# A change to a kernel

A Trainium2 kernel in raw Bass for eight cores. Each change is traced through the code before it is run; then its result is given, and at the end why.

## The inputs

From the reference program:

~~~python
kernel_name = 'mk_prb_d2_jaxref_r8_9e3bfd'
~~~

The reference program's inputs, by name, type and shape, before any split over the cores:

~~~text
L0_attn_x: float32 [2, 1024, 512]
L0_attn_Wq: float32 [512, 16, 32]
L0_attn_bq: float32 [16, 32]
L0_attn_Wk: float32 [512, 16, 8]
L0_attn_bk: float32 [16, 8]
L0_attn_Wv: float32 [512, 16, 8]
L0_attn_bv: float32 [16, 8]
L0_ffn_W: float32 [512, 512]
L0_ffn_b: float32 [512]
L0_ffn_A: float32 [64, 512]
L0_ffn_B: float32 [512, 64]
L0_ffn_gate_w: float32 [4, 512]
L0_ffn_gate_b: float32 [4]
L1_attn_wq: float32 [512, 512]
L1_attn_wk: float32 [512, 512]
L1_attn_wv: float32 [512, 512]
L1_attn_wo: float32 [512, 512]
L1_ffn_A: float32 [4, 16, 512]
L1_ffn_B: float32 [4, 512, 16]
L1_ffn_Wr: float32 [4, 512]
~~~

## The kernel

This version passes the check below. Parts that the changes do not touch are left out, as marked.

~~~python
from contextlib import ExitStack
import concourse.bass as bass
import concourse.mybir as mybir
import numpy as np
F32 = mybir.dt.float32
F32R = mybir.dt.float32r
BF16 = mybir.dt.bfloat16
ALU = mybir.AluOpType
ACT = mybir.ActivationFunctionType
AX = mybir.AxisListType
CORES = 8
P = 128
EMB = 512
CH = EMB // P
BATCH, SEQ = 2, 1024
SHARE = CORES // BATCH
T = SEQ // P
OWN = (0, T // 2)
NQT = len(OWN)
QS = NQT * P
HEADS = 32
HD = EMB // HEADS
HKV = HEADS // 4
REP = HEADS // HKV
NQ = HD * HKV
# ... lines 26 to 29 left out
NEXP, LORA_R = 4, 16
R1 = NEXP * LORA_R
LORA_SCALE = 16.0 / LORA_R ** 0.5
EPS = 1e-5
SM_SCALE = 1.0 / HD ** 0.5
# ... lines 35 to 45 stand in the diff
PIECES = [(h, qt, kh) for qt, kh in ((0, 0), (1, 0), (1, 1)) for h in range(HG)]
SECOND = 2 * HG
def others_before(kb):
    return kb % (T // 2) - (kb % (T // 2) > OWN[0])
def first_query(kb):
    return kb // (T // 2) * P + (0 if kb in OWN else others_before(kb) * P // (SHARE - 1) // 2 * 2)
def masked_to(kb):
    return kb // (T // 2) * P + (P if kb in OWN else min(P, ((others_before(kb) + 1) * P + 1) // (SHARE - 1) + 1))
def after(eng, sem, n):
    if n > 0:
        eng.wait_ge(sem, n)
# ... lines 57 to 64 stand in the diff
    return 16 * 2 * (1 + sum(buffer_of(n) == buffer_of(job) for n in range(job)))
def attention_plan():
    ahead = [("S", u, n) for qt in range(NQT) for u in range(NSTK) for n in range(qt * HG, (qt + 1) * HG)][:EARLY]
    queue = [("S", u, n) for u in range(GROUPS) for n in range(len(PIECES)) if ("S", u, n) not in ahead]
    for u in range(GROUPS):
        at = queue.index(("S", u, len(PIECES) - 1)) + 1
# ... lines 71 to 74 left out
    for x in range(GROUPS * T):
        u, kb = divmod(x, T)
# ... lines 77 to 96 left out
DONE_C = CH - 1
# ... lines 98 to 102 left out
S_RING, X_RING, P_RING = 3, 2, 4
TAIL = S_AT[("TURN", 0)]
def s_bank(k):
    return k % S_RING if k < TAIL else 0
EARLY_AT = (0, 5, EARLY - 5)
SECOND_EARLY = 2
def build(nc, x_d, wq0_d, w0r_d, biases_d, wff_d, lb0_d, wq_d, wk_d, wv_d, wo_d, w1m_d, lb1_d,
          cos_d, sin_d, mask_d, out_d):
    ctx = ExitStack()
    with ctx:
        def sb(name, shape, dt=F32):
# ... lines 114 to 121 stand in the diff
        lb0 = sb("lb0", [R0 + 1, EMB])
        lb1 = sb("lb1", [R1, EMB])
        biases = sb("biases", [P, 3 * NQ + NG0 + EMB])
        bias0, gate_b, raw_bq = biases[:, 0:3 * NQ], biases[:, 3 * NQ:3 * NQ + NG0], biases[:, 3 * NQ + NG0:]
        cos_t = sb("cos_t", [P, T, GF])
# ... lines 127 to 133 stand in the diff
        neg_half = sb("neg_half", [P, 1])
        lowest = sb("lowest", [P, NG0])
# ... lines 136 to 147 left out
        mx0, sm0, rc0 = sb("mx0", [P, HD]), sb("sm0", [P, HD]), sb("rc0", [P, HD])
        rmask = sb("rmask", [P, NG0 - 1])
        midm = sb("midm", [P, R0 + 1])
# ... lines 151 to 165 stand in the diff
            po_s = later.enter_context(nc.sbuf_tensor("po_s", [P, QS], F32))
            on = later.enter_context(nc.sbuf_tensor("on", [P, NQT, HEADS, HD], F32))
# ... lines 168 to 174 stand in the diff
            pass
        wq_p = [sb("wq_hi", [P, CH, EMB], F32R), sb("wq_lo", [P, CH, EMB], F32R)]
        with ExitStack() as early:
            w0_p = [early.enter_context(nc.sbuf_tensor(f"w0_{n}", [P, CH, W0], F32R)) for n in ("hi", "lo")]
            wff_p = [early.enter_context(nc.sbuf_tensor(f"wff_{n}", [P, CH, EMB], F32R)) for n in ("hi", "lo")]
# ... lines 180 to 187 stand in the diff
            on_p = [later.enter_context(nc.sbuf_tensor(f"on_{n}", [P, NQT, CH, P], F32R)) for n in ("hi", "lo")]
            midc_t = later.enter_context(nc.sbuf_tensor("midc_t", [R1, NQT, P], F32))
# ... lines 190 to 202 stand in the diff
        b_tr1, b_p1, b_p2, b_tr2, b_k, b_v, b_kt, b_own = (ps[:, n, :] for n in range(8))
        po = ps[:, 7, 0:QS]
        high_ps = ps[:, 3:7, :].bitcast(F32R)
        lg0, pmax = b_p1[:, 3 * NQ + R0:W0], b_p1[:, W0:W0 + NG0]
        sc_p = b_own[:, 0:HD * HD].rearrange("p (d e) -> p d e", d=HD)
# ... lines 208 to 210 left out
        names = """memz consts bias_in lb0_in wk_in wv_in wq_in wo_in tab_in stair_in
            wq_sum w0_r wff_r wk_r wv_r wq_r wq_ps wq_done wo_r wo_low stair_r
            stat1 agg1 var1 rstd1 nmr1 xn1_r t1_full xn1h_r t1_sub xn1l_r
# ... lines 214 to 222 stand in the diff
        wff_in = [sem(f"wff_in{c}") for c in range(CH)]
        w0_in = [sem(f"w0_in{c}") for c in range(CH)]
        x_in = [sem(f"x_in{t}") for t in range(T)]
        parts_out = [sem(f"parts_out{n}") for n in range(3)]
        first_in = [sem(f"first_in{n}") for n in range(NSTK)]
        tile1_in = [sem(f"tile1_in{n}") for n in range(NSTK)]
        second_in = [sem(f"second_in{n}") for n in range(NSTK)]
        shift_in = [sem(f"shift_in{n}") for n in range(NSTK)]
        x_t = x_d.rearrange("(t p) e -> t p e", p=P)
        rows = "(c p) e -> p c e"
        block = ctx.enter_context(nc.Block())
        @block.sync
        def _(sp):
            sp.dma_start(xs[:, 0, :], x_t[0]).then_inc(x_in[0], 16)
# ... lines 237 to 250 left out
            sp.wait_ge(S["wk_r"], 1 + CH)
            sp.dma_start(raws[0][:, :, :], wq_d.rearrange(rows, p=P)).then_inc(S["wq_in"], 16)
            sp.dma_start(xs[:, 4, :], x_t[4]).then_inc(x_in[4], 16)
            sp.dma_start(cos_t[:, :, :], cos_d.rearrange("(t p) d -> p t d", p=P)).then_inc(S["tab_in"], 16)
            sp.dma_start(sin_t[:, :, :], sin_d.rearrange("(t p) d -> p t d", p=P)).then_inc(S["tab_in"], 16)
            sp.dma_start(w1m[:, :, :], w1m_d.rearrange(rows, p=P)).then_inc(S["tab_in"], 16)
            sp.dma_start(lb1[:, :], lb1_d).then_inc(S["tab_in"], 16)
            sp.wait_ge(S["wv_r"], 1 + CH)
            sp.dma_start(stair_f[:, :], mask_d).then_inc(S["stair_in"], 16)
            for t in range(5, T):
                sp.dma_start(xs[:, t, :], x_t[t]).then_inc(x_in[t], 16)
            def write_parts(n):
                t, qk = JOBS[n]
                sp.wait_ge(S["low_r"], n + 1)
# ... lines 265 to 285 stand in the diff
                load_keys(u, 0, SEQ, first_in[u % NSTK])
# ... lines 287 to 295 stand in the diff
            for n in range(len(JOBS)):
                write_parts(n)
                if n == JOBS.index((T // 2 - 1, "k")):
                    written(n - 1, n)
                    sp.wait_ge(S["wq_r"], 1)
                    sp.wait_ge(S["wq_done"], CH)
# ... lines 302 to 307 stand in the diff
                    written(JOBS.index((OWN[1], "q")))
                    for u in range(SECOND_EARLY):
                        load_queries(u, P, QS, tile1_in[u])
            written(*range(len(JOBS) - 3, len(JOBS)))
# ... lines 312 to 315 left out
            for e in PLAN:
                if e[0] == "SHIFT":
# ... lines 318 to 321 left out
                    if e[1] == 1:
                        sp.wait_ge(S["v_full"], T)
                        sp.dma_start(wo_raw[:, :, :], wo_d.rearrange(rows, p=P)).then_inc(S["wo_in"], 16)
                elif e[0] == "X" and e[2] == T - 1 and e[1] + NSTK < GROUPS:
                    load_again(e[1] + NSTK)
            for i in range(NQT):
                sp.wait_ge(S["y_r"], i + 1)
                sp.dma_start(out_d[i * P:(i + 1) * P, :], outs[:, i, :]).then_inc(S["y_out"], 16)
            sp.wait_ge(S["y_out"], 16 * NQT)
        @block.gpsimd
        def _(pool):
# ... lines 333 to 338 stand in the diff
            g.memset(midm[:, R0:R0 + 1], 1.0).then_inc(S["consts"], 1)
            pool.wait_ge(S["memz"], 3)
            for m in (ident, identb):
                g.affine_select(out=m[:, :], in_=m[:, :], compare_op=ALU.not_equal, fill=1.0, base=0,
                                pattern=[[-1, P]], channel_multiplier=1).then_inc(S["consts"], 1)
            g.affine_select(out=below[:, :, :], in_=below[:, :, :], compare_op=ALU.is_ge, fill=1.0, base=0,
                            pattern=[[-1, NEXP], [1, NEXP]], channel_multiplier=0).then_inc(S["consts"], 1)
            pool.wait_ge(S["consts"], 6)
            def rstd_of(t, n):
                pool.wait_ge(S[f"var{n}"], t + 1)
                after(pool, S[f"xn{n}_r"], t - 1)
                slot = stat_slot(t, n)
# ... lines 351 to 371 stand in the diff
                h = HD // 2
                pool.wait_ge(S["qkv_r"], t + 1)
                after(pool, S["sc_r"], 2 * t)
                d = half * h
                g.tensor_tensor(prod_qk[:, d:d + h], q[:, d:d + h].unsqueeze(2).broadcast_to([P, h, HD, HKV]),
                                k.unsqueeze(1).broadcast_to([P, h, HD, HKV]), ALU.mult).then_inc(S["prod_r"], 1)
# ... lines 378 to 391 left out
            for t in range(T):
# ... lines 393 to 405 left out
                elif 2 <= t < T - 2:
                    rstd_of(t + 2, 1)
# ... lines 408 to 420 stand in the diff
                    pool.wait_ge(S["x_read"], n + 1)
                    diag = probs[:, n % P_RING, :, OWN.index(kb) * P:(OWN.index(kb) + 1) * P]
                    g.affine_select(out=diag, in_=diag, compare_op=ALU.is_ge, fill=0.0, base=0,
                                    pattern=[[0, HG], [1, P]], channel_multiplier=-1).then_inc(S["sel_r"], 1)
                elif e[1] == 2 and kb % 4 in (1, 2):
# ... lines 426 to 429 left out
        def _(pe):
            te = nc.tensor
            def project(bank, xt, w, done, between={}, stop=True):
                n = bank.shape[-1]
                pairs = [(c, 0, k) for c in range(CH) for k in range(2)] + [(c, 1, 0) for c in range(CH)]
                for i, (c, a, k) in enumerate(pairs):
# ... lines 436 to 439 left out
                    last = te.matmul(bank, xt[a][:, c, :], w[k][:, c, 0:n], start=(i == 0),
                                     stop=(stop and i == len(pairs) - 1))
                last.then_inc(S[done[0]], 1)
            def turn(bank, src, done):
                for c in range(CH):
                    last = te.matmul(bank[:, c * P:(c + 1) * P], src[:, c * P:(c + 1) * P], ident[:, :],
                                     start=(c == 0), stop=(c == CH - 1), is_transpose=True)
                last.then_inc(S[done], 1)
            def take_off(bank, negative, high, done):
                te.matmul(bank.rearrange("p (c n) -> p c n", c=CH), negative[:, :], high, start=False, stop=True,
                          skip_group_check=True).then_inc(S[done], 1)
# ... lines 451 to 464 left out
            def project_k(r, between={}):
                if r == 0:
                    pe.wait_ge(S["wk_r"], 1 + CH)
                pe.wait_ge(S["xn2h_r"], r + 1)
                if r == T - 1:
                    pe.wait_ge(S["x1_r"], T)
                else:
                    after(pe, S["roped_r"], JOBS.index((r - 1, "k")) + 1 if r else 0)
                project(b_own if r == T - 1 else b_k, xn2_pair(r), wk_p, ("k_full", "xn2l_r", r + 1), between)
            def project_v(r, between={}):
                if r == 0:
                    pe.wait_ge(S["wv_r"], 1 + CH)
                    pe.wait_ge(S["wq_done"], CH - 1)
                after(pe, S["v_r"], r)
                project(b_v, xn2_pair(r), wv_p, ("v_full", "xn2l_r", r + 1), between)
            def turn2(r):
                pe.wait_ge(S["xn2_r"], r + 1)
                after(pe, S["xn2l_r"], r)
                if r == 0:
                    pe.wait_ge(S["wv_r"], 1 + CH)
                if r - 1 in OWN:
                    pe.wait_ge(S["roped_r"], JOBS.index((r - 1, "q")) + 1)
                turn(b_tr2, xn2, "t2_full")
            def sub2(r):
                pe.wait_ge(S["xn2h_r"], r + 1)
                take_off(b_tr2, negr, xn2_pair(r)[0][:, :, :], "t2_sub")
            def bank_of(n):
                return b_tr2 if n == len(JOBS) - 1 else b_kt
            def turn_job(n):
                pe.wait_ge(S["roped_r"], n + 1)
                if n == len(JOBS) - 1:
                    pe.wait_ge(S["xn2l_r"], T)
                else:
# ... lines 498 to 506 stand in the diff
                def turn_mid():
                    pe.wait_ge(S["midm_r"], t + 1)
                    te.matmul(b_tr1[0:R0 + 1, 0:P], midm[:, :], ident[:, :], is_transpose=True, start=True,
                              stop=True).then_inc(S["tmid_full"], 1)
                after(pe, S["x1a_r"], t)
                if t == 0:
                    between = {2 * c: lambda c=c: pe.wait_ge(wff_low, c + 1) for c in range(CH)}
                    between[11] = turn_mid
                    pe.wait_ge(S["lb0_in"], 16)
                else:
# ... lines 517 to 524 stand in the diff
                pe.wait_ge(S["midt_r"], t + 1)
                te.matmul(b_p2, mid_t[:, :], lb0[:, :], start=False, stop=True).then_inc(S["p2_full"], 1)
                if t + 1 < T:
                    sub1(t + 1)
# ... lines 529 to 546 stand in the diff
                        pe.wait_ge(S["wq_r"], 1)
                        pe.wait_ge(S["wq_done"], CH)
                        pe.wait_ge(S["tab_in"], 16 * 4)
                    pe.wait_ge(S["xn2l_r"], r + 1)
                    project(b_tr2, xn2_p, wq_p, ("q_full", "xn2l_r", r + 1))
                    after(pe, S["low_r"], jobs[-1] + 1 if jobs else 0)
                    for c in range(CH):
                        for a in range(2):
# ... lines 555 to 561 stand in the diff
            for t in range(T):
                step(t)
            def s_free(e):
                after(pe, S["s_read"], S_AT[e] - S_RING + 1 if S_AT[e] < TAIL else S_AT[e])
                return ps[:, s_bank(S_AT[e]), :]
# ... lines 567 to 584 stand in the diff
            def scores(u, kb):
# ... lines 586 to 605 stand in the diff
                                         start=False, stop=True, skip_group_check=True)
                last.then_inc(S["x_full"], 1)
            def weighted(u, kb):
                n = X_AT[("X", u, kb)]
                if kb in OWN:
                    pe.wait_ge(S["sel_r"], u * NQT + OWN.index(kb) + 1)
                pe.wait_ge(S["x_read"], n + 1)
                if kb == 0:
# ... lines 614 to 620 stand in the diff
                pe.wait_ge(S["po_r"], u + 1)
                bank = s_free(("OUT", u))
                for i in range(NQT):
                    last = te.transpose(bank[:, i * P:(i + 1) * P], po_s[:, i * P:(i + 1) * P], ident[:, :])
                last.then_inc(S["s_full"], 1)
            def turn_done(i):
                if i == 0:
                    pe.wait_ge(S["mid1_r"], NQT)
                bank = s_free(("TURN", i))
# ... lines 630 to 632 left out
                te.matmul(bank[0:R1, DONE_C * P:(DONE_C + 1) * P], mid1[:, i, :], ident[:, :], start=False, stop=True,
                          is_transpose=True, skip_group_check=True).then_inc(S["s_full"], 1)
# ... lines 635 to 639 left out
            def project_done(i, n):
                bank = ps[:, 1 + i, :]
# ... lines 642 to 647 left out
                if n == 2 * DONE_C + 1:
                    pe.wait_ge(S["s_read"], S_AT[("TURN", i)] + 1)
# ... lines 650 to 652 left out
            def early_pieces(n):
                for _ in range(n):
                    score_piece(*next(early)[1:])
            def piece():
                early_pieces(1)
            q4, k5, k6, k7 = range(len(JOBS) - 4, len(JOBS))
            for name in ("midt_r", "qkv_r", "midm_r", "x1a_r"):
                pe.wait_ge(S[name], T)
# ... lines 661 to 675 stand in the diff
                pe.wait_ge(S[name], len(JOBS))
            pe.wait_ge(S["m_r"], NQT)
            pe.wait_ge(S["ones_r"], 2)
            early_pieces(EARLY - 13)
# ... lines 680 to 699 left out
            for i in range(NQT):
                last = te.matmul(last_c[:, i * P:(i + 1) * P], on[:, i].rearrange("p h d -> p (h d)")[:, DONE_C * P:], ident[:, :],
# ... lines 702 to 704 left out
            te.matmul(last_c.rearrange("p (i n) -> p i n", i=NQT), negr[:, :], on_p[0][:, :, DONE_C, :], start=False, stop=True,
                      skip_group_check=True).then_inc(S["tc_sub"], 1)
            for i in range(NQT):
                for k in range(2):
                    te.matmul(ps[:, 1 + i, :], on_p[0][:, i, DONE_C, :], wo_p[k][:, DONE_C, :], start=False, stop=False,
                              skip_group_check=True)
            pe.wait_ge(S["onl_r"], 1)
            for i in range(NQT):
                te.matmul(ps[:, 1 + i, :], on_p[1][:, i, DONE_C, :], wo_p[0][:, DONE_C, :], start=False, stop=True,
                          skip_group_check=True).then_inc(S["y_full"], 1)
        @block.scalar
        def _(act):
            sc = nc.scalar
# ... lines 718 to 723 left out
            def pair2(t, low):
# ... lines 725 to 732 left out
                sc.copy(flat(pair[low][:, :, :]), b_tr2).then_inc(S["xn2l_r" if low else "xn2h_r"], 1)
            def rank_columns(t):
# ... lines 735 to 737 left out
                for n, hi in enumerate(RANKS):
                    last = sc.activation(midm[:, lo:hi], b_p1[:, 3 * NQ + lo:3 * NQ + hi], ACT.Copy,
                                         scale=1.0 if n == 0 else rmask[:, n - 1:n])
                    lo = hi
                last.then_inc(S["midm_r"], 1)
            def normal(t, n):
                act.wait_ge(S[f"nmr{n}"], t + 1)
                after(act, S[f"t{n}_full"], t)
# ... lines 746 to 758 stand in the diff
                    sc.copy(flat(banks), flat(raw[:, :, :]))
                sc.copy(flat(pair[0][:, :, :]), flat(raw[:, :, :])).then_inc(S[done], 1)
            def high_of_wq(first):
                act.wait_ge(S["wq_in"], 16)
                for c in (first, first + 1):
                    after(act, S["wq_done"], c - 1 if first else 0)
                    sc.copy(high_ps[:, 2 + c % 2, :], raws[0][:, c, :]).then_inc(S["wq_ps"], 1)
            def values(t):
                act.wait_ge(S["v_full"], t + 1)
                sc.copy(vpad[:, t, :, 0:HD], b_v.rearrange("p (h d) -> p h d", d=HD)).then_inc(S["v_r"], 1)
# ... lines 769 to 773 left out
            def step(t):
                r = t - 2
                jobs = [n for n, (k, _) in enumerate(JOBS) if k == t - 3]
# ... lines 777 to 801 left out
                    exponentials0(t)
                if r - 1 in OWN:
# ... lines 804 to 811 stand in the diff
                    high_of(raws[0], wq_p, "wq_r", "wq_in", 16)
                    high_of_wq(2)
# ... lines 814 to 816 left out
                    rank_columns(t + 1)
                elif t + 1 < T:
# ... lines 819 to 825 stand in the diff
                    act.wait_ge(S["m_full"], i + 1)
                    after(act, S["mid1_r"], i)
                    sc.copy(m_s[:, :], b_kt[:, 0:R1 + NEXP]).then_inc(S["m_r"], 1)
            normal(0, 1)
            for c in range(CH):
                act.wait_ge(S["wq_sum"], c + 1)
                sc.copy(w0_p[0][:, c, :], raw0[:, c, :]).then_inc(S["w0_r"], 1)
# ... lines 833 to 843 left out
            for t in range(T):
                step(t)
                if t == 2:
                    act.wait_ge(S["stair_in"], 16)
                    sc.copy(stair[:, :], stair_f[:, :]).then_inc(S["stair_r"], 1)
            q4, k5, k6, k7 = range(len(JOBS) - 4, len(JOBS))
            normal(T - 2, 2)
            pair2(T - 2, 0)
            pair2(T - 2, 1)
# ... lines 853 to 869 stand in the diff
                n = X_AT[("X", u, kb)]
                act.wait_ge(S["x_full"], n + 1)
                after(act, S["pv_done"], n - P_RING + 1)
                q0 = first_query(kb)
                src = ps[:, S_RING + n % X_RING * 2:S_RING + n % X_RING * 2 + 2, :].rearrange("p b (j q) -> p (b j) q", j=2)[:, :, q0:QS]
                sc.activation(probs[:, n % P_RING, :, q0:QS], src, ACT.Exp, scale=SM_SCALE).then_inc(S["x_read"], 1)
            def read_out(u):
                act.wait_ge(S["pv_done"], (u + 1) * T)
                after(act, S["s_full"], S_AT[("OUT", u - 1)] + 1 if u else 0)
                sc.copy(po_s[:, :], po).then_inc(S["po_r"], 1)
            act.wait_ge(S["q_full"], NQT)
# ... lines 881 to 896 left out
        def _(dve):
            v = nc.vector
            def stats(t, n):
                slot = stat_slot(t, n)
# ... lines 901 to 964 left out
            def rope(n):
                t, qk = JOBS[n]
                dve.wait_ge(S[qk + "_full"], (t if qk == "k" else OWN.index(t)) + 1)
                bank = b_tr2 if qk == "q" else b_own if t == T - 1 else b_k
# ... lines 969 to 972 left out
                src = bank.rearrange("p (g d) -> p g d", d=GF)
                s = ropes[:, 1, :].rearrange("p (g d) -> p g d", d=GF)
                for a, b in ((0, h), (h, 0)):
                    last = v.tensor_tensor(s[:, :, a:a + h], src[:, :, b:b + h],
# ... lines 977 to 983 left out
                v.tensor_tensor(roped[n % 2], bank, ropes[:, 1, :], ALU.add).then_inc(S["roped_r"], 1)
            def gates(i, n):
                lg1 = m_s[:, R1:]
                other = lg1p.unsqueeze(1).broadcast_to([P, NEXP, NEXP])
                own = lg1.unsqueeze(2).broadcast_to([P, NEXP, NEXP])
# ... lines 989 to 1026 left out
            def step(t):
                b, r = t - 1, t - 3
                todo = list(range(11)) if r in OWN else []
                jobs = [n for n, (k, _) in enumerate(JOBS) if k == r]
# ... lines 1031 to 1110 left out
            def low_of(t, c):
                if t < 3:
                    raw, pair, done = ((raws[0], wk_p, "wk_r"), (raw_v, wv_p, "wv_r"), (raws[0], wq_p, "wq_r"))[t]
                    bank = ps[:, 3 + c, :]
                    if t == 2:
                        dve.wait_ge(S["wq_ps"], c + 1)
                        bank, done = ps[:, 5 + c % 2, :], "wq_done"
                    else:
                        dve.wait_ge(S[done], 1)
                    v.tensor_tensor(pair[1][:, c, :], raw[:, c, :], bank, ALU.subtract).then_inc(S[done], 1)
            def low0(c):
                dve.wait_ge(S["w0_r"], c + 1)
                v.tensor_tensor(w0_p[1][:, c, :], raw0[:, c, :], w0_p[0][:, c, :].bitcast(F32), ALU.subtract).then_inc(w0_low, 1)
# ... lines 1124 to 1130 stand in the diff
                    v.tensor_reduce(raw0[:, c, 0:NQ], raws[0][:, c, :].rearrange("p (f r) -> p f r", r=REP), AX.X,
                                    ALU.add).then_inc(S["wq_sum"], 1)
# ... lines 1133 to 1139 left out
            for c in range(CH):
                dve.wait_ge(S["wff_r"], c + 1)
                v.tensor_tensor(wff_p[1][:, c, :], raws[1][:, c, :], ps[:, 3 + c, :], ALU.subtract).then_inc(wff_low, 1)
            for t in range(T):
                step(t)
            def row_max(u, n):
                h, qt, kh = PIECES[n]
                k = S_AT[("S", u, n)]
                dve.wait_ge(S["s_full"], k + 1)
# ... lines 1149 to 1155 stand in the diff
                else:
# ... lines 1157 to 1174 stand in the diff
                after(dve, S["s_read"], S_AT[("OUT", u - 1)] + 1 if u else 0)
                src = ps[:, s_bank(k), 0:QS].rearrange("p (i h w) -> p i h w", i=NQT, h=HG)
                v.reciprocal(rsum[:, :, :], src[:, :, :, HD]).then_inc(S["rs_r"], 1)
                dve.wait_ge(S["rs_r"], u + 1)
                for i in range(NQT):
                    last = v.tensor_tensor(on[:, i, u * HG:(u + 1) * HG, :], src[:, i, :, 0:HD],
                                           rsum[:, i, :].unsqueeze(2).broadcast_to([P, HG, HD]), ALU.mult)
                last.then_inc(S["s_read"], 1)
            def split_done(i):
                bank = ps[:, 0, :]
                chunks = bank[:, 0:DONE_C * P].rearrange("p (c n) -> p c n", c=DONE_C)
                dve.wait_ge(S["s_full"], S_AT[("TURN", i)] + 1)
                v.tensor_copy(midc_t[:, i, :], bank[0:R1, DONE_C * P:(DONE_C + 1) * P]).then_inc(S["mct_r"], 1)
                v.tensor_copy(on_p[0][:, i, 0:DONE_C, :], chunks).then_inc(S["onh_r"], 1)
                dve.wait_ge(S["tc_sub"], i + 1)
                v.tensor_copy(on_p[1][:, i, 0:DONE_C, :], chunks).then_inc(S["s_read"], 1)
# ... lines 1191 to 1194 left out
            k5, k6, k7 = range(len(JOBS) - 3, len(JOBS))
# ... lines 1196 to 1228 left out
def token_order(j):
    own = np.arange(j, SEQ, SHARE)
# ... lines 1231 to 1238 left out
def kernel(**inputs):
# ... lines 1240 to 1257 left out
    for c in range(CORES):
# ... lines 1259 to 1261 left out
        own = {"x": a["L0_attn_x"][c // SHARE][order], **shared, "cos": cos, "sin": sin, "stair": stair}
# ... lines 1263 to 1269 left out
    own = [o.reshape(T, P)[list(OWN)].reshape(-1) for o in orders]
# ... lines 1271 to 1274 left out
~~~

## The check

Each version is built for the chip and then run in the instruction-level simulator with its race detector on. The run must end, and the outputs must be finite and agree with the reference within bounds. A version can fail by a data race, a semaphore race, a deadlock, NaN or inf, wrong values, a read of memory that it has not written, or a refusal by the build. The simulator fills memory that was never written with NaN and refuses most reads of bytes that still belong to an earlier tile. The race detector takes semaphore waits and drains, with what follows from them, as order. Queue order serves between TensorE's matmuls and transposes, except in the row-tile case below; on another engine it does not order a compute instruction's write after an earlier compute instruction's read, whatever the distance. It also counts as data races, when nothing orders them, two engines on one PSUM bank and 32-partition quadrant, reads included; two matmuls from different row tiles of one tiling mode into one bank and quadrant; and two Pool instructions in which different Q7 cores both read or both write the same 16 partitions, the cores being counted from each operand's start partition. A wait on an engine's compute instruction covers its earlier compute instructions. Most reads of SBUF or PSUM bytes last written under another tensor's name are refused, padding included.

## Change 1, to the kernel above

~~~diff
--- before.py
+++ after.py
@@ -35,11 +35,13 @@
 HG = 4
 GROUPS = HEADS // HG
 GF = HG * HD
-NPARTS = 3
+NPARTS = 2
 NT = NPARTS * (NPARTS + 1) // 2
 KR = NT * HD
+ROWS = P // 2
+PAIRS = HG // 2
+LOADS = 4
 MASKED = -1e30
-ONES = float(np.uint32(0x3F803F80).view(np.float32))
 OW = 32
 NSTK = 4
 HALF = SEQ // 2
@@ -57,8 +59,6 @@
 def stat_slot(t, n):
     return 2 * (n - 1) + t % 2
 JOBS = [(t, qk) for t in range(T) for qk in ("k", "q") if qk == "k" or t in OWN]
-def place(job, k):
-    return k if JOBS[job][1] == "q" else NPARTS - 1 - k
 def buffer_of(job):
     return 2 if job == len(JOBS) - 1 else job % 2
 def parts_written(job):
@@ -114,8 +114,8 @@
             return ctx.enter_context(nc.sbuf_tensor(name, shape, dt))
         def sem(name):
             return ctx.enter_context(nc.semaphore(name))
-        kparts_d = nc.dram_tensor("kparts", [2, CH, NPARTS, GF, SEQ], BF16, kind="Internal").ap()
-        qparts_d = nc.dram_tensor("qparts", [2, CH, NPARTS, GF, QS], BF16, kind="Internal").ap()
+        kparts_d = nc.dram_tensor("kparts", [2, CH, NPARTS, GF, SEQ], F32, kind="Internal").ap()
+        qparts_d = nc.dram_tensor("qparts", [2, CH, NPARTS, GF, QS], F32, kind="Internal").ap()
         xs = sb("xs", [P, T, EMB])
         vpad = sb("vpad", [P, T, HEADS, OW])
         w1m = sb("w1m", [P, CH, R1 + NEXP])
@@ -127,7 +127,6 @@
         sin_t = sb("sin_t", [P, T, GF])
         ident = sb("ident", [P, P])
         identb = sb("identb", [P, P], BF16)
-        negb = sb("negb", [P, P], BF16)
         negr = sb("negr", [P, P], F32R)
         stair = sb("stair", [P, HALF], BF16)
         below = sb("below", [P, NEXP, NEXP])
@@ -151,15 +150,16 @@
         mid_t = sb("mid_t", [R0 + 1, P])
         ropes = sb("ropes", [P, 2, EMB])
         roped = [ropes[:, 0, :], raw_bq]
-        part = [sb(f"part{n}", [P, CH, NPARTS, P], BF16) for n in range(2)]
+        part = [sb(f"part{n}", [P, CH, NPARTS, P], F32R) for n in range(2)]
+        ones_t = sb("ones_t", [2, ROWS])
         m_s = sb("m_s", [P, R1 + NEXP])
         mid1 = sb("mid1", [P, NQT, R1])
         ngm, gsum, grec = sb("ngm", [P, 1]), sb("gsum", [P, 1]), sb("grec", [P, 1])
         eg1 = sb("eg1", [P, NEXP])
         eqm, cnt = (sb(n, [P, NEXP, NEXP]) for n in ("eqm", "cnt"))
-        pmx = sb("pmx", [P, NSTK, HG, 3])
-        nshift = sb("nshift", [P, 2, HG, NQT], BF16)
-        shift_t = [sb(f"shift_t{n}", [2 * HG * NQT, P], BF16) for n in range(NSTK)]
+        pmx = sb("pmx", [P, NSTK, 2, PAIRS, 3])
+        nshift = sb("nshift", [P, 2, 2, PAIRS, NQT], BF16)
+        shift_t = [sb(f"shift_t{n}", [2 * HG * NQT, P]) for n in range(2)]
         rsum = sb("rsum", [P, NQT, HG])
         with ExitStack() as later:
             masked = later.enter_context(nc.sbuf_tensor("masked", [P, 2, HALF], BF16))
@@ -168,7 +168,7 @@
         prod_qk = sb("prod_qk", [P, HD, HD, HKV])
         with nc.sbuf_tensor("raws1", [P, CH, EMB], F32) as raws1:
             pass
-        with nc.sbuf_tensor("part2", [P, CH, NPARTS, P], BF16) as part2:
+        with nc.sbuf_tensor("part2", [P, CH, NPARTS, P], F32R) as part2:
             part.append(part2)
         prod_av = sb("prod_av", [P, HD, HKV, HD])
         with nc.sbuf_tensor("probs", [P, P_RING, HG, QS], F32) as probs:
@@ -180,8 +180,8 @@
             wk_p = [early.enter_context(nc.sbuf_tensor(f"wk_{n}", [P, CH, EMB], F32R)) for n in ("hi", "lo")]
             wv_p = [early.enter_context(nc.sbuf_tensor(f"wv_{n}", [P, CH, EMB], F32R)) for n in ("hi", "lo")]
         with ExitStack() as later:
-            late_stk = [(later.enter_context(nc.sbuf_tensor(f"q_stk{n}", [P, HG, QS], BF16)),
-                         later.enter_context(nc.sbuf_tensor(f"k_stk{n}", [P, HG, SEQ], BF16))) for n in range(1, NSTK)]
+            late_stk = [(later.enter_context(nc.sbuf_tensor(f"q_stk{n}", [P, PAIRS, QS], F32)),
+                         later.enter_context(nc.sbuf_tensor(f"k_stk{n}", [P, PAIRS, SEQ], F32))) for n in range(1, NSTK)]
             later.enter_context(nc.sbuf_tensor("unused", [P, 2 * CH * (W0 + EMB) - (NSTK - 1) * HG * (QS + SEQ) // 2], F32))
             wo_raw = later.enter_context(nc.sbuf_tensor("wo_raw", [P, CH, EMB], F32))
             wo_p = [later.enter_context(nc.sbuf_tensor(f"wo_{n}", [P, CH, EMB], F32R)) for n in ("hi", "lo")]
@@ -190,13 +190,14 @@
             outs = later.enter_context(nc.sbuf_tensor("outs", [P, NQT, EMB], F32))
         ctx.enter_context(nc.sbuf_tensor("early_weights", [P, 2 * CH * (W0 + 3 * EMB)], F32))
         with ExitStack() as later:
-            q_stk0 = later.enter_context(nc.sbuf_tensor("q_stk0", [P, HG, QS], BF16))
-            k_stk0 = later.enter_context(nc.sbuf_tensor("k_stk0", [P, HG, SEQ], BF16))
+            q_stk0 = later.enter_context(nc.sbuf_tensor("q_stk0", [P, PAIRS, QS], F32))
+            k_stk0 = later.enter_context(nc.sbuf_tensor("k_stk0", [P, PAIRS, SEQ], F32))
         raws = [sb("raws0", [P, CH, EMB]), raws1]
         with nc.sbuf_tensor("raw_v", [P, CH, EMB], F32) as raw_v:
             pass
+        with nc.sbuf_tensor("stair_f", [P, HALF], F32) as stair_f:
+            pass
         raw0 = sb("raw0", [P, CH, W0])
-        stair_f = sb("stair_f", [P, HALF])
         q_stk = [q_stk0] + [q for q, _ in late_stk]
         k_stk = [k_stk0] + [k for _, k in late_stk]
         ps = ctx.enter_context(nc.psum_tensor("ps", [P, 8, 512], F32))
@@ -214,9 +215,9 @@
             p1_full qkv_r lg0_r pmax_r mask_r midm_r tmid_full midt_r ff_done p2_full
             prod_r pav_last sc_r mx_r sub_r pe_r sm_r rc_r pav_r att_r attn_r x1a_r x1_r
             stat2 agg2 var2 rstd2 nmr2 xn2_r t2_full xn2h_r t2_sub xn2l_r
-            k_full v_full q_full v_r turned_r rope_r roped_r kt_full hi_r hi_sub mid_r mid_sub low_r m_full m_r
+            k_full v_full q_full v_r turned_r rope_r roped_r kt_full hi_r hi_sub low_r m_full m_r
             ngm_r lgp_r eg_r gt_r eq_r eqm_r cnt_r rank_r ge_r gsum_r grec_r gate_r mid1_r
-            ones_r pads_r s_full s_read pm_r nh_r nl_r x_full x_read sel_r pv_done po_r rs_r
+            ones_r one_r pads_r s_full s_read pm_r nh_r nl_r x_full x_read sel_r pv_done po_r rs_r
             tc_full onh_r tc_sub onl_r mct_r y_full y_r y_out""".split()
         S = {n: sem(n) for n in names}
         w0_low, wff_low = sem("w0_low"), sem("wff_low")
@@ -265,21 +266,27 @@
                 to, i = (qparts_d, OWN.index(t)) if qk == "q" else (kparts_d, t)
                 for half in range(2):
                     sp.dma_start(to[half, :, :, :, i * P:(i + 1) * P].rearrange("c m r s -> r (c m) s"),
-                                 part[buffer_of(n)][half * GF:(half + 1) * GF].rearrange("r c m s -> r (c m) s")).then_inc(parts_out[buffer_of(n)], 16)
-            def of_group(parts, u):
-                return parts[u % 2, u // 2].rearrange("m (d h) s -> (m d) h s", h=HG)
+                                 part[buffer_of(n)][half * GF:(half + 1) * GF].bitcast(F32).rearrange("r c m s -> r (c m) s")).then_inc(parts_out[buffer_of(n)], 16)
+            def of_group(parts, u, half):
+                return parts[u % 2, u // 2].rearrange("m (d g j) s -> j (m d) g s", g=PAIRS, j=2)[half]
             def load_queries(u, q0, q1, done):
-                at = 0
-                for n in range(NPARTS, 0, -1):
-                    sp.dma_start(q_stk[u % NSTK][at:at + n * HD, :, q0:q1],
-                                 of_group(qparts_d, u)[0:n * HD, :, q0:q1]).then_inc(done, 16)
-                    at += n * HD
+                for half in range(2):
+                    src, at = of_group(qparts_d, u, half)[:, :, q0:q1], half * ROWS
+                    sp.dma_start(q_stk[u % NSTK][at:at + 2 * HD, :, q0:q1], src).then_inc(done, 16)
+                    sp.dma_start(q_stk[u % NSTK][at + 2 * HD:at + KR, :, q0:q1], src[0:HD]).then_inc(done, 16)
             def load_keys(u, k0, k1, done):
-                at = 0
-                for n in range(NPARTS, 0, -1):
-                    sp.dma_start(k_stk[u % NSTK][at:at + n * HD, :, k0:k1],
-                                 of_group(kparts_d, u)[(NPARTS - n) * HD:, :, k0:k1]).then_inc(done, 16)
-                    at += n * HD
+                for half in range(2):
+                    src, at = of_group(kparts_d, u, half)[:, :, k0:k1], half * ROWS
+                    sp.dma_start(k_stk[u % NSTK][at:at + HD, :, k0:k1], src[0:HD]).then_inc(done, 16)
+                    sp.dma_start(k_stk[u % NSTK][at + HD:at + KR, :, k0:k1], src).then_inc(done, 16)
+            def ones_rows(n):
+                if n == 0:
+                    sp.wait_ge(S["one_r"], 1)
+                    sp.wait_ge(S["stair_r"], 1)
+                for half in range(2):
+                    at = half * ROWS + KR
+                    sp.dma_start(k_stk[n][at:at + 2, :, :].rearrange("p g (x s) -> p (g x) s", s=ROWS),
+                                 ones_t[:, :].unsqueeze(1).broadcast_to([2, PAIRS * SEQ // ROWS, ROWS])).then_inc(S["pads_r"], 16)
             def load_again(u):
                 sp.wait_ge(S["x_full"], X_AT[("X", u - NSTK, T - 1)] + 1)
                 load_queries(u, 0, QS, first_in[u % NSTK])
@@ -287,9 +294,11 @@
             def shift_rows(u):
                 slot = u % NSTK
                 sp.wait_ge(S["s_read"], S_AT[("SHIFT", u)] + 1)
-                for n in range(2):
-                    sp.dma_start(q_stk[slot][KR + n:KR + n + 1, :, :].rearrange("p h s -> p (h s)"),
-                                 shift_t[slot][n * HG * NQT:(n + 1) * HG * NQT, :]).then_inc(shift_in[slot], 16)
+                for half in range(2):
+                    for n in range(2):
+                        at, row = half * ROWS + KR + n, (half * 2 + n) * PAIRS * NQT
+                        sp.dma_start(q_stk[slot][at:at + 1, :, :].rearrange("p g s -> p (g s)"),
+                                     shift_t[u % 2][row:row + PAIRS * NQT, :]).then_inc(shift_in[slot], 16)
             def written(*jobs):
                 for n in jobs:
                     sp.wait_ge(parts_out[buffer_of(n)], parts_written(n))
@@ -302,6 +311,7 @@
                     for u in range(NSTK):
                         if u == 1:
                             sp.wait_ge(S["p2_full"], T)
+                        ones_rows(u)
                         load_queries(u, 0, P, first_in[u])
                         load_keys(u, 0, HALF, first_in[u])
                 elif n == JOBS.index((OWN[1], "q")) + 1:
@@ -333,6 +343,7 @@
             g = nc.gpsimd
             g.memset(ident[:, :], 0.0).then_inc(S["memz"], 1)
             g.memset(identb[:, :], 0.0).then_inc(S["memz"], 1)
+            g.memset(ones_t[:, :], 1.0).then_inc(S["one_r"], 1)
             g.memset(below[:, :, :], 0.0).then_inc(S["memz"], 1)
             g.memset(neg_half[:, :], -0.5).then_inc(S["consts"], 1)
             g.memset(lowest[:, :], -3.0e38).then_inc(S["consts"], 1)
@@ -351,21 +362,6 @@
                 g.tensor_tensor(rstd[:, slot], vare[:, slot], neg_half[:, :], ALU.pow).then_inc(S[f"rstd{n}"], 1)
                 pool.wait_ge(S[f"rstd{n}"], t + 1)
                 g.tensor_scalar(nmr[:, slot], agg[:, slot, 0:1], rstd[:, slot], -1.0, ALU.mult, ALU.mult).then_inc(S[f"nmr{n}"], 1)
-            def ones_row(n):
-                if n == 0:
-                    pool.wait_ge(S["wq_r"], 1)
-                    pool.wait_ge(S["wq_done"], CH)
-                    pool.wait_ge(S["stair_r"], 1)
-                else:
-                    pool.wait_ge(S["p2_full"], T)
-                pool.wait_ge(S["prod_r"], 2 * (6 if n == 0 else T))
-                pool.wait_ge(S["pav_r"], 2 * 5 if n == 0 else 2 * T - 1)
-                pool.wait_ge(S["nmr2"], 4 if n == 0 else T)
-                pool.wait_ge(S["nmr1"], T)
-                after(pool, S["pads_r"], n)
-                rows = k_stk[n][KR:KR + 2, :, :].rearrange("p h s -> p (h s)").bitcast(F32)
-                g.memset(rows, ONES).then_inc(S["pads_r"], 1)
-                pool.wait_ge(S["pads_r"], n + 1)
             def products_qk(t, half):
                 q = qkv[:, t % 3, 0:NQ].rearrange("p (d g) -> p d g", g=HKV)
                 k = qkv[:, t % 3, NQ:2 * NQ].rearrange("p (d g) -> p d g", g=HKV)
@@ -408,13 +404,9 @@
                 if t >= 2:
                     products_av(t - 1, 0)
                     products_av(t - 1, 1)
-                if t == 5:
-                    ones_row(0)
             products_av(T - 1, 0)
             rstd_of(T - 2, 2)
             rstd_of(T - 1, 2)
-            for n in range(1, NSTK):
-                ones_row(n)
             for n, e in enumerate(e for e in PLAN if e[0] == "X"):
                 kb = e[2]
                 if kb in OWN:
@@ -498,9 +490,9 @@
                     after(pe, S["low_r"], n)
                 after(pe, S["m_r"], sum(r + 2 < JOBS[n][0] + 3 for r in OWN))
                 turn(bank_of(n), roped[n % 2], "kt_full")
-            def sub_job(n, k):
-                pe.wait_ge(S[("hi_r", "mid_r")[k]], n + 1)
-                take_off(bank_of(n), negb, part[buffer_of(n)][:, :, place(n, k), :], ("hi_sub", "mid_sub")[k])
+            def sub_job(n):
+                pe.wait_ge(S["hi_r"], n + 1)
+                take_off(bank_of(n), negr, part[buffer_of(n)][:, :, 0, :], "hi_sub")
             def step(t):
                 r = t - 2
                 jobs = [n for n, (k, _) in enumerate(JOBS) if k == t - 3]
@@ -517,8 +509,6 @@
                     between = {4: turn_mid}
                 if t == T - 1:
                     between[8] = lambda: turn_job(jobs[0])
-                if t - 4 in OWN:
-                    between[2] = lambda: sub_job(JOBS.index((t - 4, "q")), 1)
                 project(b_p2, xn1_p, wff_p, ("ff_done", "xn1l_r", t + 1), between, stop=False)
                 if t + 1 < T:
                     turn1(t + 1)
@@ -529,18 +519,16 @@
                     between = {7: lambda: turn2(r), 11: lambda: sub2(r)} if r >= 0 else {}
                     if jobs:
                         between[1] = lambda: turn_job(jobs[0])
-                        between[5] = lambda: sub_job(jobs[0], 0)
-                        between[9] = lambda: sub_job(jobs[0], 1)
+                        between[5] = lambda: sub_job(jobs[0])
                     project1(t + 1, between)
                 else:
                     turn2(r)
-                    sub_job(jobs[0], 0)
+                    sub_job(jobs[0])
                     sub2(r)
-                    sub_job(jobs[0], 1)
                 if r >= 0:
                     project_k(r)
                     project_v(r, {8: lambda: turn2(T - 2)} if t == T - 1 else
-                              {6: lambda: turn_job(jobs[1]), 10: lambda: sub_job(jobs[1], 0)} if jobs[1:] else {})
+                              {6: lambda: turn_job(jobs[1]), 10: lambda: sub_job(jobs[1])} if jobs[1:] else {})
                 if r in OWN:
                     i = OWN.index(r)
                     if i == 0:
@@ -555,7 +543,7 @@
                             last = te.matmul(b_kt[:, 0:R1 + NEXP], xn2_p[a][:, c, :].bitcast(F32), w1m[:, c, :],
                                              start=(c == 0 and a == 0), stop=(c == CH - 1 and a == 1))
                     last.then_inc(S["m_full"], 1)
-            pe.wait_ge(S["consts"], 8)
+            pe.wait_ge(S["consts"], 7)
             turn1(0)
             sub1(0)
             project1(0, {2 * c: lambda c=c: pe.wait_ge(w0_low, c + 1) for c in range(CH)})
@@ -567,18 +555,20 @@
             def score_piece(u, n):
                 h, qt, kh = PIECES[n]
                 if n == 0:
-                    pe.wait_ge(first_in[u % NSTK], (u // NSTK + 1) * 16 * 2 * NPARTS)
+                    pe.wait_ge(first_in[u % NSTK], (u // NSTK + 1) * 16 * 2 * LOADS)
                 elif u < NSTK and n == HG:
-                    pe.wait_ge(tile1_in[u], 16 * NPARTS)
+                    pe.wait_ge(tile1_in[u], 16 * LOADS)
                 elif u < NSTK and n == SECOND:
-                    pe.wait_ge(second_in[u], 16 * NPARTS)
+                    pe.wait_ge(second_in[u], 16 * LOADS)
                 bank = s_free(("S", u, n))
-                te.matmul(bank, q_stk[u % NSTK][0:KR, h, qt * P:(qt + 1) * P],
-                          k_stk[u % NSTK][0:KR, h, kh * HALF:(kh + 1) * HALF], start=True, stop=True).then_inc(S["s_full"], 1)
+                g, at = h // 2, h % 2 * ROWS
+                te.matmul(bank, q_stk[u % NSTK][at:at + KR, g, qt * P:(qt + 1) * P].bitcast(F32R),
+                          k_stk[u % NSTK][at:at + KR, g, kh * HALF:(kh + 1) * HALF].bitcast(F32R), start=True, stop=True,
+                          tile_position=(at, 0)).then_inc(S["s_full"], 1)
             def shifts(u):
                 pe.wait_ge(S["nl_r"], u + 1)
                 bank = s_free(("SHIFT", u))
-                te.transpose(bank.bitcast(BF16)[0:2 * HG * NQT, 0:P], nshift[:, :, :, :].rearrange("p n h k -> p (n h k)"),
+                te.transpose(bank.bitcast(BF16)[0:2 * HG * NQT, 0:P], nshift[:, :, :, :, :].rearrange("p j n g k -> p (j n g k)"),
                              identb[:, :]).then_inc(S["s_full"], 1)
             def x_view(n):
                 return ps[:, S_RING + n % X_RING * 2:S_RING + n % X_RING * 2 + 2, :]
@@ -586,20 +576,22 @@
                 n = X_AT[("X", u, kb)]
                 slot = u % NSTK
                 if kb == 0:
-                    pe.wait_ge(shift_in[slot], (u // NSTK + 1) * 32)
+                    pe.wait_ge(shift_in[slot], (u // NSTK + 1) * 64)
                     if u < NSTK:
-                        pe.wait_ge(S["pads_r"], u + 1)
+                        pe.wait_ge(S["pads_r"], 32 * (u + 1))
                 after(pe, S["x_read"], n - X_RING + 1)
                 q0, q1 = first_query(kb), masked_to(kb)
                 view = x_view(n)
                 stairs = kb not in OWN
                 k0 = (kb % (T // 2)) * P
-                for b in range(2):
-                    for j in range(2):
-                        last = te.matmul(view[:, b, j * 256 + q0:(j + 1) * 256], k_stk[slot][0:KR + 2, 2 * b + j, kb * P:(kb + 1) * P],
-                                         q_stk[slot][0:KR + 2, 2 * b + j, q0:QS], start=(j == 0), stop=(j == 1 and not stairs),
-                                         skip_group_check=True)
-                    if stairs:
+                for g in range(PAIRS):
+                    for b in range(2):
+                        rows = slice(b * ROWS, b * ROWS + KR + 2)
+                        last = te.matmul(view[:, b, g * QS + q0:(g + 1) * QS], k_stk[slot][rows, g, kb * P:(kb + 1) * P].bitcast(F32R),
+                                         q_stk[slot][rows, g, q0:QS].bitcast(F32R), start=(g == 0), stop=(g == 1 and not stairs),
+                                         skip_group_check=True, tile_position=(b * ROWS, 0))
+                if stairs:
+                    for b in range(2):
                         at = kb // (T // 2) * P
                         last = te.matmul(view[:, b].rearrange("p (j q) -> p j q", j=2)[:, :, q0:q1], stair[:, k0:k0 + P],
                                          identb[:, q0 - at:q1 - at].unsqueeze(1).broadcast_to([P, 2, q1 - q0]),
@@ -614,7 +606,7 @@
                     after(pe, S["po_r"], u)
                 q0 = first_query(kb)
                 for j in range(HG):
-                    last = te.matmul(po[j * OW:(j + 1) * OW, q0:QS], vpad[:, kb, u * HG + j, :], probs[:, n % P_RING, j, q0:QS],
+                    last = te.matmul(po[j * OW:(j + 1) * OW, q0:QS], vpad[:, kb, u * HG + j, :], probs[:, n % P_RING, j % 2 * PAIRS + j // 2, q0:QS],
                                      start=(kb == 0), stop=(kb == T - 1), tile_position=(0, j * OW))
                 last.then_inc(S["pv_done"], 1)
             def turn_out(u):
@@ -661,15 +653,13 @@
             pe.wait_ge(S["stair_r"], 1)
             early_pieces(2)
             turn_job(q4)
-            project_k(T - 2, {1: lambda: sub2(T - 2), 7: lambda: sub_job(q4, 0), 9: piece, 11: lambda: sub_job(q4, 1)})
-            project_v(T - 2, {3: lambda: turn2(T - 1), 5: lambda: turn_job(k5), 9: lambda: sub_job(k5, 0)})
-            project_k(T - 1, {1: lambda: sub2(T - 1), 3: lambda: sub_job(k5, 1), 5: piece, 6: lambda: turn_job(k6), 8: piece,
-                              9: lambda: sub_job(k6, 0), 11: piece})
+            project_k(T - 2, {1: lambda: sub2(T - 2), 7: lambda: sub_job(q4), 9: piece})
+            project_v(T - 2, {3: lambda: turn2(T - 1), 5: lambda: turn_job(k5), 9: lambda: sub_job(k5)})
+            project_k(T - 1, {1: lambda: sub2(T - 1), 5: piece, 6: lambda: turn_job(k6), 8: piece,
+                              9: lambda: sub_job(k6), 11: piece})
             piece()
-            project_v(T - 1, {1: lambda: sub_job(k6, 1), 4: piece, 8: lambda: turn_job(k7), 9: piece, 11: lambda: sub_job(k7, 0)})
-            early_pieces(2)
-            sub_job(k7, 1)
-            early_pieces(2)
+            project_v(T - 1, {4: piece, 8: lambda: turn_job(k7), 9: piece, 11: lambda: sub_job(k7)})
+            early_pieces(4)
             for name in ("xn2l_r", "v_r"):
                 pe.wait_ge(S[name], T)
             for name in ("roped_r", "low_r"):
@@ -746,13 +736,13 @@
                 sc.activation((xn1 if n == 1 else xn2)[:, :], xs[:, t, :], ACT.Identity, bias=nmr[:, stat_slot(t, n)],
                               scale=rstd[:, stat_slot(t, n)]).then_inc(S[f"xn{n}_r"], 1)
             def job(n, k):
-                act.wait_ge(S[("kt_full", "hi_sub", "mid_sub")[k]], n + 1)
+                act.wait_ge(S[("kt_full", "hi_sub")[k]], n + 1)
                 if k == 0 and buffer_of(n) == 2:
                     act.wait_ge(S["att_r"], 2 * T)
                 elif k == 0 and n >= 2:
                     act.wait_ge(parts_out[buffer_of(n)], parts_written(n - 2))
                 bank = b_tr2 if n == len(JOBS) - 1 else b_kt
-                sc.copy(part[buffer_of(n)][:, :, place(n, k), :], bank.rearrange("p (c n) -> p c n", c=CH)).then_inc(S[("hi_r", "mid_r", "low_r")[k]], 1)
+                sc.copy(part[buffer_of(n)][:, :, k, :], bank.rearrange("p (c n) -> p c n", c=CH)).then_inc(S[("hi_r", "low_r")[k]], 1)
             def high_of(raw, pair, done, wait, n, banks=None):
                 act.wait_ge(S[wait], n)
                 if banks is not None:
@@ -804,8 +794,6 @@
                     i = OWN.index(r - 1)
                     act.wait_ge(S["ngm_r"], i + 1)
                     sc.activation(eg1[:, :], m_s[:, R1:], ACT.Exp, bias=ngm[:, :]).then_inc(S["eg_r"], 1)
-                if jobs:
-                    job(jobs[0], 2)
                 if r >= 0:
                     pair2(r, 1)
                 if t == 2:
@@ -819,7 +807,7 @@
                     exponentials0(t)
                     rank_columns(t + 1)
                 for n in jobs[1:] if t < T - 1 else ():
-                    for k in range(3):
+                    for k in range(NPARTS):
                         job(n, k)
                 if r in OWN:
                     i = OWN.index(r)
@@ -853,17 +841,15 @@
             job(q4, 0)
             values(T - 3)
             job(q4, 1)
-            job(q4, 2)
             normal(T - 1, 2)
             job(k5, 0)
             pair2(T - 1, 0)
             job(k5, 1)
             pair2(T - 1, 1)
-            job(k5, 2)
             values(T - 2)
-            for k in range(3):
+            for k in range(NPARTS):
                 job(k6, k)
-            for k in range(3):
+            for k in range(NPARTS):
                 job(k7, k)
             values(T - 1)
             def exponentials(u, kb):
@@ -1124,7 +1110,6 @@
             stats(0, 1)
             dve.wait_ge(S["consts"], 6)
             v.tensor_scalar(negr[:, :], ident[:, :], -1.0, None, ALU.mult).then_inc(S["consts"], 1)
-            v.tensor_scalar(negb[:, :], ident[:, :], -1.0, None, ALU.mult).then_inc(S["consts"], 1)
             for c in range(CH + 1):
                 if c < CH:
                     dve.wait_ge(w0_in[c], 32)
@@ -1149,7 +1134,7 @@
                 if n == 0:
                     after(dve, S["nl_r"], u - NSTK + 1)
                 src = ps[:, s_bank(k), :]
-                col = pmx[:, u % NSTK, h, qt + kh:qt + kh + 1]
+                col = pmx[:, u % NSTK, h % 2, h // 2, qt + kh:qt + kh + 1]
                 if qt == kh:
                     after(dve, S["s_read"], k - 1)
                     v.tensor_tensor_reduce(masked[:, k % 2, :], src, stair[:, :], 1.0, -3.0e38, ALU.add, ALU.max, col).then_inc(S["s_read"], 1)
@@ -1157,18 +1142,20 @@
                     v.tensor_reduce(col, src, AX.X, ALU.max).then_inc(S["s_read"], 1)
             def shift(u):
                 dve.wait_ge(S["s_read"], S_AT[("S", u, len(PIECES) - 1)] + 1)
-                v.tensor_tensor(pmx[:, u % NSTK, :, 1:2], pmx[:, u % NSTK, :, 1:2], pmx[:, u % NSTK, :, 2:3], ALU.max).then_inc(S["pm_r"], 1)
+                v.tensor_tensor(pmx[:, u % NSTK, :, :, 1:2], pmx[:, u % NSTK, :, :, 1:2], pmx[:, u % NSTK, :, :, 2:3], ALU.max).then_inc(S["pm_r"], 1)
                 dve.wait_ge(S["pm_r"], u + 1)
                 after(dve, S["s_full"], S_AT[("SHIFT", u - 1)] + 1 if u else 0)
-                v.tensor_scalar(nshift[:, 0], pmx[:, u % NSTK, :, 0:NQT], -1.0, None, ALU.mult).then_inc(S["nh_r"], 1)
+                own = pmx[:, u % NSTK, :, :, 0:NQT]
+                v.tensor_scalar(nshift[:, :, 0], own, -1.0, None, ALU.mult).then_inc(S["nh_r"], 1)
                 dve.wait_ge(S["nh_r"], u + 1)
-                v.scalar_tensor_tensor(out=nshift[:, 1], in0=pmx[:, u % NSTK, :, 0:NQT], scalar=-1.0, in1=nshift[:, 0],
+                v.scalar_tensor_tensor(out=nshift[:, :, 1], in0=own, scalar=-1.0, in1=nshift[:, :, 0],
                                        op0=ALU.mult, op1=ALU.subtract).then_inc(S["nl_r"], 1)
             def shift_copy(u):
                 k = S_AT[("SHIFT", u)]
                 dve.wait_ge(S["s_full"], k + 1)
-                after(dve, shift_in[u % NSTK], u // NSTK * 32)
-                v.tensor_copy(shift_t[u % NSTK][:, :], ps[:, s_bank(k), :].bitcast(BF16)[0:2 * HG * NQT, 0:P]).then_inc(S["s_read"], 1)
+                if u >= 2:
+                    dve.wait_ge(shift_in[(u - 2) % NSTK], ((u - 2) // NSTK + 1) * 64)
+                v.tensor_copy(shift_t[u % 2][:, :].bitcast(F32R), ps[:, s_bank(k), :].bitcast(BF16)[0:2 * HG * NQT, 0:P]).then_inc(S["s_read"], 1)
             def divide(u):
                 k = S_AT[("OUT", u)]
                 dve.wait_ge(S["s_full"], k + 1)
~~~

### Trace

**Step 1. Hunks in diff order.**
- Constants: NPARTS 3→2, so NT=3 and KR=48. New ROWS=64, PAIRS=2, LOADS=4. `place` is gone.
- DRAM parts become F32. `negb` is dropped, `part` becomes F32R, `ones_t` is new, and `pmx`, `nshift` and `shift_t` are reshaped.
- Stacks become `[P, PAIRS, ...]` F32. `stair_f` now overlays the start of `raw0`.
- Semaphores: `mid_r` and `mid_sub` are gone, `one_r` is new, and `pads_r` is now raised by DMAs.
- SP: new loads, `ones_rows`, and four shift DMAs per group.
- Pool: `ones_row` is removed and the `ones_t` memset is added.
- PE: one `sub_job` per job, row-tiled pieces and scores, new wait counts, permuted `probs` index.
- ACT: two copies per job.
- DVE: permuted maxima, two shift buffers.

**Step 2. Do the stack rows form the right product?** The query src has 32 rows, hi then lo. Rows at..at+32 get hi, lo, and the next 16 get hi. Keys: rows 0..16 hi, 16..32 hi, 32..48 lo. The products are hi·hi, lo·hi and hi·lo, which is the intended split. In `m (d g j) s`, head = 2g+j. `score_piece` uses g=h//2 and at=h%2*64: h=3 gives g=1, rows 64..112. These agree.

**Step 3. Does the space change?** Bytes per partition: `part` 2×(4096−3072)=+2048, `negb` −256, `stair_f` −2048, `ones_t` +256. `shift_t` stays at 1024 in total, and `pmx` and `nshift` are unchanged. These changes sum to zero, but with `stair_f` moved, `raw_v` now reaches 960 bytes past the old top. Stack 0 is 2048+8192 both before and after. Each late stack also keeps 10240 bytes, so `unused` stays right.

**Step 4. Is `stair_f` overwritten or read wrongly?** It shares bytes with `raw_v` and `raw0`. Its DMA follows `sp.wait_ge(S["wv_r"], 1 + CH)`, by which time ACT and DVE have read `raw_v`. The stack 0 loads come after `ones_rows(0)`, which waits for `stair_r`, so ACT's read is done. The overlay holds.

**Step 5. Are the job chains complete?** `job(n,0)` waits for `kt_full` and writes part 0. `sub_job` waits for `hi_r`, subtracts part 0 with `negr` (F32R with F32R), and raises `hi_sub`. `job(n,1)` then raises `low_r`. SP waits for `low_r` n+1, and so does the next turn, except the last job's, which waits for `xn2l_r` T. Nothing printed still waits for `mid_r` or `mid_sub`. The `consts` total drops by one and PE waits for 7.

**Step 6. Do the load counts match?** The first loads are 4 query and 4 key DMAs: 128 = 16·2·4. `tile1_in` gets 64 = 16·LOADS, and `second_in` is expected at 64 in the same way. Each reload adds 128. A shift gives 4 DMAs, 64 per group, and `scores` waits for (u//4+1)·64. For u=2, `shift_copy` waits for `shift_in[0]` ≥ 64; for u=6, for `shift_in[2]` ≥ 128. Each case is the group that last used that buffer.

**Step 7. Are shift rows placed correctly?** `nshift` flattens (j n g k) with strides 8, 4, 2, 1. The DMA starts at row (half*2+n)·4 and takes 4 rows of 128, giving 512 elements in (g, k) order. The target row is 2·256 = 512. For half 1, n 1, source row 12 goes to partition 64+48+1=113. This is right.

**Step 8. Do row tiles meet in one bank?** In `scores`, b=0 uses rows 0..50 and bank view[:,0]; b=1 uses rows 64..114 and view[:,1]. The order is g0b0, g0b1, g1b0, g1b1. The `start` at g=0 clears only its own bank. The stair matmul uses the full array, a different tiling mode. Pieces rotate over 3 banks and `s_free` waits for the DVE read before reuse. The Trainium skill's TensorE page says matmuls end in program order, so `x_full` on the last one covers the earlier row tile. The exponentials' slot is b*2+g, and `j % 2 * PAIRS + j // 2` gives the same: head 2 reads slot 1.

**Step 9. Are the F32R views legal?** Stack bytes arrive through F32-to-F32 DMAs from rounded parts. The ones and bf16 shifts are exact. `first_query` is even, so even column counts result. DMA dtypes match, so SP does no cast. Whether the builder objects to a bitcast view is not shown.

**Step 10. Who orders the ones rows?** `ones_rows(n)` issues two DMAs, each `.then_inc(S["pads_r"], 16)`. Trips:
- n=0: waits for `one_r` and `stair_r`, then issues A0, A1 (+32 in all).
- n=1: after `p2_full` ≥ T, issues B0, B1.
- n=2, 3: C0, C1 and D0, D1, with no wait on `pads_r` between.

PE at u=0, kb=0 does `pe.wait_ge(S["pads_r"], 32 * (u + 1))`, that is ≥ 32. Could B0 and A0 supply that 32 while A1 is still landing? Does `p2_full` show that A1 has landed? No: it counts PE matmuls, and SP never waits for `pads_r` in the printed lines. Does `first_in[0]` or `shift_in[0]` show A1's increment? Those are raised by other DMAs on the same queue. The Trainium skill's DMA page states that completion is not FIFO per issuing engine, and that two in-flight DMAs on one semaphore can let a threshold pass early.

For u=1 the wait is 64 and C and D can fill it; for u=2 it is 96 and D can fill it. Only u=3, at 128, is the full total. The old code avoided this through Pool: each `ones_row` ended in `pool.wait_ge(S["pads_r"], n + 1)`. That serialising wait went with the block.

**Step 11. Remaining places.** `ones_t` is read after `one_r`, so it is written. `memz` still totals 3. Four different stacks are targets of the ones DMAs, so they do not overwrite one another. The hidden SP lines after `written(...)` cannot order n=0 against n=1, since both are issued before them.

**Step 12. Weighing.** Data layout, bank use and totals close. The open fault is `pads_r`, shared by eight DMAs with thresholds at 32, 64 and 96 that different increments can meet. It exists on every schedule as a missing order. The semaphore ambiguity is expected to be named.

Verdict before the run: it fails with a semaphore race (chance of passing: 17 in 100).

### Result

The version failed with a semaphore race.

~~~text
SemaphoreRace: PE (I-1393) waits for semaphore $192 pads_r >= 32, which can be met by SP (I-107) (incremented it to 16), SP (I-108) (incremented it to 32) and also by SP (I-138) (incremented it to 112), SP (I-139) (incremented it to 128): on hardware the wait may pass after either.
~~~

## Trying a fix

Step 10 found this fault: PE's pads_r >= 32 is its u = 0 wait, SP's I-107 and I-108 are A0 and A1, and I-138 and I-139 are D0 and D1. Waiting for the full 32 * NSTK = 128 leaves no substitute increment and needs no new semaphore.

~~~diff
--- before.py
+++ after.py
@@ -579,5 +579,5 @@
                     pe.wait_ge(shift_in[slot], (u // NSTK + 1) * 64)
                     if u < NSTK:
-                        pe.wait_ge(S["pads_r"], 32 * (u + 1))
+                        pe.wait_ge(S["pads_r"], 32 * NSTK)
                 after(pe, S["x_read"], n - X_RING + 1)
                 q0, q1 = first_query(kb), masked_to(kb)
~~~

Eight DMAs add 16 each, so 128 needs every one and orders all ones rows before the first scores. SP issues them in its job loop, before any shift rows, and they wait on nothing from scores, so no cycle arises. The waits for u = 1 to 3 then pass at once. Space and semaphore counts stay. What remains is a fault hidden behind this one, in the row tiles, the F32R views or the rearranged stacks. Chance of passing: 77 in 100.

The patched version passed the check.

The run confirms that the full total of 128 closes the semaphore race and that nothing hidden behind it fails this check; it was not run on a chip. The patch cures the fault but orders more than needed: group 0's first scores now also wait for the ones rows of stacks 1 to 3. All printed waits on `pads_r` are covered, so no second place needs mending.

## Why change 1 failed

The deciding rule is that DMAs of one queue need not complete in issue order, so a threshold on a semaphore that they share shows that particular DMAs have landed only when every increment that it does not count is ordered after the wait or after the increments that it counts. Its ground, that completion is not FIFO per issuing engine and that two in-flight DMAs on one semaphore can let a threshold pass early, comes from the Trainium skill's DMA page. Before the change, Pool memsets raised `pads_r`, and each was followed by `pool.wait_ge(S["pads_r"], n + 1)`, so no later increment could stand in for an earlier one. By the same rule, on a chip the `pads_r` threshold alone does not show that stack 0's ones rows have landed. It was not run there.

The trace in hindsight. The forecast was right, and step 10 decided it, naming the removed Pool wait correctly. One statement is false, without effect on the verdict: step 6 says that for u=6 `shift_copy` waits for `shift_in[2]`, but `(u - 2) % NSTK` is 4 % 4 = 0, so it waits for `shift_in[0]` ≥ 128, the semaphore of group 4, which last used that buffer. Step 9 left open whether the builder objects to the bitcast views; the reported run got past the build, and the patched version keeps them, so that doubt is closed for the build. Step 6's `second_in` count rested on left-out lines.

To carry over. When writes move from an engine that waits after each one to DMAs issued without waits, check every threshold on their shared semaphore: every increment that a threshold does not count must be ordered after the wait, or after the increments that it counts. Waiting for the full total, giving each buffer its own semaphore, or waiting for the earlier DMAs before issuing the later ones each achieves this.
